# Attention scores as direct fp32 matmuls on the raw keys, with the bf16 split of queries and keys removed

A Trainium2 kernel in raw Bass, reviewed for correctness before it was run.

## The reference

~~~python
import numpy as np
import jax
import jax.numpy as jnp
def _softmax(x, axis=-1):
    return jax.nn.softmax(x, axis=axis)
def _gelu(x):
    return jax.nn.gelu(x, approximate=True)
def _silu(x):
    return jax.nn.silu(x)
def _sigmoid(x):
    return jax.nn.sigmoid(x)
def _layernorm(x, axis=-1, eps=1e-05):
    m = jnp.mean(x, axis=axis, keepdims=True)
    v = jnp.var(x, axis=axis, keepdims=True)
    return (x - m) / jnp.sqrt(v + eps)
def _scatter_add(tgt, idx, src, axis=0):
    return tgt.at[idx].add(src)
def _segment_sum(src, seg, n):
    return jax.ops.segment_sum(src, seg, n)
kernel_name = 'mk_flamingo_gated_d1_seqx_r2_8a8de3'
def setup_inputs(seed: int=0):
    np.random.seed(seed)
    _w = jnp.asarray
    def _rec_inputs():
        import jax
        import jax.numpy as jnp
        _rk = jax.random.key(seed)
        x = -0.0003929 + 0.9999 * jax.random.normal(jax.random.fold_in(_rk, 1), (8, 224, 2048), jnp.float32)
        _lenS = 224 - jax.random.randint(jax.random.fold_in(_rk, 7), (8,), 0, max(1, 224 // 4) + 1, jnp.int32)
        _lenS2 = 750 - jax.random.randint(jax.random.fold_in(_rk, 8), (8,), 0, max(1, 750 // 4) + 1, jnp.int32)
        _ctx_1024P = jax.random.normal(jax.random.fold_in(_rk, 11), (8, 16, 512), jnp.float32)
        _ctx_1024c = jax.random.dirichlet(jax.random.fold_in(_rk, 511), 0.3 * jnp.ones((16,), jnp.float32), (8, 750))
        _ctx_1024t = jnp.einsum('bsk,bkd->bsd', _ctx_1024c, _ctx_1024P)
        _ctx_1024t = _ctx_1024t * jax.lax.rsqrt(jnp.mean(jnp.square(_ctx_1024t)) + 1e-12) * 0.953939
        ctx_1024 = -1.39393e-06 + 0.999914 * (_ctx_1024t + 0.3 * jax.random.normal(jax.random.fold_in(_rk, 611), (8, 750, 512), jnp.float32))
        _validS = jnp.arange(224)[None, :] < _lenS[:, None]
        _validS2 = jnp.arange(750)[None, :] < _lenS2[:, None]
        _causal = jnp.tril(jnp.ones((224, 224), dtype=bool))
        mask_SxS2_ff0 = jnp.where(jnp.ones((224, 750), dtype=bool), 0.0, -1000000000.0).astype(jnp.float32)
        _g = jax.random.normal(jax.random.fold_in(_rk, 9001), (2, 1), jnp.float32)
        _g = jnp.sign(_g) * jnp.maximum(jnp.abs(_g), 1.0) + (_g == 0) * 1.0
        g_xattn = _g[0]
        g_ffn = _g[1]
        return (x, ctx_1024, mask_SxS2_ff0, g_xattn, g_ffn)
    x, ctx_1024, mask_SxS2_ff0, g_xattn, g_ffn = _rec_inputs()
    def _L0_xattn_setup():
        import math
        import jax, jax.numpy as jnp
        import numpy as np
        N_HEADS = 32
        N_KV_HEADS = 8
        N_REP = N_HEADS // N_KV_HEADS
        HEAD_DIM = 2048 // N_HEADS
        key = jax.random.key(seed)
        kq, kk, kv = jax.random.split(key, 3)
        B, S, T = (2, 1024, 1024)
        q = jax.random.normal(kq, (B, S, N_HEADS * HEAD_DIM), dtype=jnp.float32)
        k = jax.random.normal(kk, (B, T, N_KV_HEADS * HEAD_DIM), dtype=jnp.float32)
        v = jax.random.normal(kv, (B, T, N_KV_HEADS * HEAD_DIM), dtype=jnp.float32)
        mask = jnp.zeros((S, T), dtype=jnp.float32)
        return {'q': q, 'k': k, 'v': v, 'start_pos': 0, 'mask': mask}
    _L0_xattn_all = _L0_xattn_setup()
    _L0_xattn_in = {k: v for k, v in _L0_xattn_all.items() if k in ()}
    del _L0_xattn_all
    def _L0_ffn_setup():
        import jax, jax.numpy as jnp
        import numpy as np
        HID, BOT, RDIM, NSLOT, K, VB = (2048, 64, 48, 512, 8, 128)
        TAU_LOW, TAU_HIGH, EARLY_EXIT = (0.5, 2.0, 0.05)
        def _uncertainty(h, Wu1, bu1, Wu2, bu2):
            var = jnp.var(h, axis=-1)
            log_var = jnp.log1p(var)
            norm_var = log_var / (jnp.mean(log_var) + 1e-06)
            learned = (jax.nn.gelu(h @ Wu1.T + bu1) @ Wu2.T + bu2)[..., 0]
            return jnp.clip(norm_var * 0.5 + jax.nn.sigmoid(learned) * 2.5, 0.0, 5.0)
        key = jax.random.key(seed)
        ks = jax.random.split(key, 12)
        B, S = (2, 1024)
        return {'hidden_states': jax.random.normal(ks[0], (B, S, HID), dtype=jnp.float32), 'Wq': jax.random.normal(ks[1], (BOT, HID), dtype=jnp.float32) / np.sqrt(HID), 'Wr': jax.random.normal(ks[2], (RDIM, BOT), dtype=jnp.float32) / np.sqrt(BOT), 'aux_keys': jax.random.normal(ks[3], (NSLOT, BOT), dtype=jnp.float32) * 0.01, 'aux_values': jax.random.normal(ks[4], (NSLOT, HID), dtype=jnp.float32) * 0.02, 'Wvd': jax.random.normal(ks[5], (VB, HID), dtype=jnp.float32) * 0.1 / np.sqrt(HID), 'Wvu': jax.random.normal(ks[6], (HID, VB), dtype=jnp.float32) * 0.1 / np.sqrt(VB), 'Wu1': jax.random.normal(ks[7], (HID // 4, HID), dtype=jnp.float32) / np.sqrt(HID), 'bu1': jnp.zeros((HID // 4,), dtype=jnp.float32), 'Wu2': jax.random.normal(ks[8], (1, HID // 4), dtype=jnp.float32) * 0.01, 'bu2': jnp.zeros((1,), dtype=jnp.float32), 'gate_w1': jnp.float32(0.5), 'gate_bias': jnp.float32(-1.0), 'log_rel': jnp.zeros((NSLOT,), dtype=jnp.float32)}
    _L0_ffn_all = _L0_ffn_setup()
    _L0_ffn_in = {k: v for k, v in _L0_ffn_all.items() if k in ('Wq', 'Wr', 'aux_keys', 'aux_values', 'Wvd', 'Wvu', 'Wu1', 'bu1', 'Wu2', 'bu2', 'gate_w1', 'gate_bias', 'log_rel')}
    del _L0_ffn_all
    return {'x': x, 'ctx_1024': ctx_1024, 'mask_SxS2_ff0': mask_SxS2_ff0, 'g_xattn': g_xattn, 'g_ffn': g_ffn, 'L0_ffn_Wq': _L0_ffn_in['Wq'], 'L0_ffn_Wr': _L0_ffn_in['Wr'], 'L0_ffn_aux_keys': _L0_ffn_in['aux_keys'], 'L0_ffn_aux_values': _L0_ffn_in['aux_values'], 'L0_ffn_Wvd': _L0_ffn_in['Wvd'], 'L0_ffn_Wvu': _L0_ffn_in['Wvu'], 'L0_ffn_Wu1': _L0_ffn_in['Wu1'], 'L0_ffn_bu1': _L0_ffn_in['bu1'], 'L0_ffn_Wu2': _L0_ffn_in['Wu2'], 'L0_ffn_bu2': _L0_ffn_in['bu2'], 'L0_ffn_gate_w1': _L0_ffn_in['gate_w1'], 'L0_ffn_gate_bias': _L0_ffn_in['gate_bias'], 'L0_ffn_log_rel': _L0_ffn_in['log_rel']}
def reference(x, ctx_1024, mask_SxS2_ff0, g_xattn, g_ffn, L0_ffn_Wq, L0_ffn_Wr, L0_ffn_aux_keys, L0_ffn_aux_values, L0_ffn_Wvd, L0_ffn_Wvu, L0_ffn_Wu1, L0_ffn_bu1, L0_ffn_Wu2, L0_ffn_bu2, L0_ffn_gate_w1, L0_ffn_gate_bias, L0_ffn_log_rel):
    import jax
    import jax.numpy as jnp
    def _L0_xattn_ref(q, k, v, start_pos, mask):
        import math
        import jax, jax.numpy as jnp
        import numpy as np
        N_HEADS = 32
        N_KV_HEADS = 8
        N_REP = N_HEADS // N_KV_HEADS
        HEAD_DIM = 2048 // N_HEADS
        b, s, _ = q.shape
        t = k.shape[1]
        xq = q.reshape(b, s, N_KV_HEADS, N_REP, HEAD_DIM)
        xk = k.reshape(b, t, N_KV_HEADS, HEAD_DIM)
        xv = v.reshape(b, t, N_KV_HEADS, HEAD_DIM)
        scores = jnp.einsum('bsgrd,btgd->bgrst', xq, xk) / math.sqrt(HEAD_DIM)
        scores = scores + mask
        probs = jax.nn.softmax(scores.astype(jnp.float32), axis=-1).astype(q.dtype)
        out = jnp.einsum('bgrst,btgd->bsgrd', probs, xv)
        return out.reshape(b, s, N_HEADS * HEAD_DIM)
    def _L0_ffn_ref(hidden_states, Wq, Wr, aux_keys, aux_values, Wvd, Wvu, Wu1, bu1, Wu2, bu2, gate_w1, gate_bias, log_rel):
        import jax, jax.numpy as jnp
        import numpy as np
        HID, BOT, RDIM, NSLOT, K, VB = (2048, 64, 48, 512, 8, 128)
        TAU_LOW, TAU_HIGH, EARLY_EXIT = (0.5, 2.0, 0.05)
        def _uncertainty(h, Wu1, bu1, Wu2, bu2):
            var = jnp.var(h, axis=-1)
            log_var = jnp.log1p(var)
            norm_var = log_var / (jnp.mean(log_var) + 1e-06)
            learned = (jax.nn.gelu(h @ Wu1.T + bu1) @ Wu2.T + bu2)[..., 0]
            return jnp.clip(norm_var * 0.5 + jax.nn.sigmoid(learned) * 2.5, 0.0, 5.0)
        query = hidden_states @ Wq.T
        rq = query @ Wr.T
        rk = aux_keys @ Wr.T
        router_scores = jnp.einsum('bsr,nr->bsn', rq, rk) / np.sqrt(RDIM) + log_rel
        top_scores, top_idx = jax.lax.top_k(router_scores, K)
        sel_keys = aux_keys[top_idx]
        attn = jnp.einsum('bsd,bskd->bsk', query, sel_keys) / np.sqrt(BOT) + log_rel[top_idx]
        w = jax.nn.softmax(attn, axis=-1)
        sel_vals = aux_values[top_idx]
        aux_out = jnp.einsum('bsk,bskh->bsh', w, sel_vals)
        aux_out = aux_out @ Wvd.T @ Wvu.T
        u = _uncertainty(hidden_states, Wu1, bu1, Wu2, bu2)
        u_norm = jnp.clip((u - TAU_LOW) / (TAU_HIGH - TAU_LOW), 0.0, 1.0)
        gate = jax.nn.sigmoid(gate_w1 * u_norm + gate_bias)
        gate = jnp.where(gate < EARLY_EXIT, 0.0, gate)
        return hidden_states + gate[..., None] * aux_out
    x = x + jnp.tanh(g_xattn[0]) * _L0_xattn_ref(_layernorm(x, axis=-1), ctx_1024, ctx_1024, 0, mask_SxS2_ff0)
    x = x + jnp.tanh(g_ffn[0]) * _L0_ffn_ref(_layernorm(x, axis=-1), L0_ffn_Wq, L0_ffn_Wr, L0_ffn_aux_keys, L0_ffn_aux_values, L0_ffn_Wvd, L0_ffn_Wvu, L0_ffn_Wu1, L0_ffn_bu1, L0_ffn_Wu2, L0_ffn_bu2, L0_ffn_gate_w1, L0_ffn_gate_bias, L0_ffn_log_rel)
    return x
_drawn_inputs = setup_inputs
def setup_inputs(seed=0):
    import zlib
    import numpy as np
    out = dict(_drawn_inputs(seed))
    spreads = {'mask_SxS2_ff0': (0.0, 0.8), 'L0_ffn_bu1': (0.0, 0.8), 'L0_ffn_log_rel': (0.0, 0.8)}
    factors = {'L0_ffn_Wq': 8.0,
     'L0_ffn_Wr': 8.0,
     'L0_ffn_aux_keys': 8.0,
     'L0_ffn_aux_values': 8.0,
     'L0_ffn_Wvd': 8.0,
     'L0_ffn_Wvu': 8.0,
     'L0_ffn_Wu1': 8.0,
     'L0_ffn_Wu2': 8.0}
    for name, (base, spread) in spreads.items():
        noise = np.random.default_rng([zlib.crc32(name.encode()), seed]).standard_normal(out[name].shape)
        drawn = base * np.exp(spread * noise) if base else spread * noise
        out[name] = jnp.asarray(drawn.astype(out[name].dtype))
    for name, factor in factors.items():
        out[name] = (out[name] * factor).astype(out[name].dtype)
    return out
~~~

## The kernel before

This version passed the check below.

Parts that the change does not touch are left out, as marked.

~~~python
from contextlib import ExitStack
import concourse.bass as bass
from concourse import mybir
ALU = mybir.AluOpType
ACT = mybir.ActivationFunctionType
AX = mybir.AxisListType
F32 = mybir.dt.float32
BF16 = mybir.dt.bfloat16
BATCH, SEQ, HID = 8, 224, 2048
CTX, CDIM = 750, 512
HEADS, KV = 32, 8
REP = HEADS // KV
D = HID // HEADS
HALF = SEQ // 2
NCH = 6
TC = CTX // NCH
GROUPS = BATCH * KV
NHALF = 2 * GROUPS
PAIRS = GROUPS // 2
PER_PAIR = 2 * 2 * REP
PAIRS_A_BATCH = PAIRS // BATCH
GW = REP * D
EPS = 1e-5
BOT, RDIM, NSLOT, TOPK, VB, F1 = 64, 48, 512, 8, 128, HID // 4
KC = HID // 128
FFN_TILES = 2 * BATCH
ROWS = BATCH * SEQ
TAU_LOW, TAU_HIGH, EARLY_EXIT = 0.5, 2.0, 0.05
ARENA = 19280
STAGE_SLOTS = 3
V2_TURNS = {(0, 3): range(0, 2), (1, 0): range(2, 5), (1, 1): range(5, 8)}
GATE_EXP = 11
GATE_BASE = 19
def high(ap):
    return ap.bitcast(BF16)[..., 1::2]
def flamingo_block(nc, x, k_t, v_rows, mask, g_x, av_t, wvd_t, w1_t, wq_t, wr, keys_t, log_rel, b1, w2, wvu_t, scalars, out):
    with ExitStack() as ctx:
        def sb(name, shape, dt=F32):
            return ctx.enter_context(nc.sbuf_tensor(name, shape, dt))
        def pb(name, shape):
            return ctx.enter_context(nc.psum_tensor(name, shape, F32))
        def sem(name):
            return ctx.enter_context(nc.semaphore(name))
# ... lines 44 to 54 left out
        arena = sb("arena", [128, ARENA])
        used = {"attention": 0, "ffn": 0}
        def carve(phase, shape, dt=F32):
            words = 1
            for n in shape[1:]:
                words *= n
            words = words * (2 if dt == BF16 else 4) // 4
            at = used[phase]
            used[phase] = at + words
            assert used[phase] <= ARENA, (phase, used[phase])
            ap = arena[0:shape[0], at:at + words]
            ap = ap.bitcast(BF16) if dt == BF16 else ap
            if len(shape) == 3:
                ap = ap.rearrange("p (a b) -> p a b", a=shape[1])
            elif len(shape) == 4:
                ap = ap.rearrange("p (a b c) -> p a b c", a=shape[1], b=shape[2])
            elif len(shape) == 5:
                ap = ap.rearrange("p (a b c d) -> p a b c d", a=shape[1], b=shape[2], c=shape[3])
            return ap
        mask_sb = carve("attention", [HALF, 2, CTX])
        k_raw = carve("attention", [128, 2, CTX])
        k_hi = carve("attention", [128, 2, CTX], BF16)
        k_lo = carve("attention", [128, 2, CTX], BF16)
        v_raw = carve("attention", [TC, 2, NCH, D])
        v_hi = carve("attention", [TC, 2, NCH, D + 1], BF16)
        v_lo = carve("attention", [TC, 2, NCH, D], BF16)
        q_rows = carve("attention", [HALF, 2, REP, 2, D])
        q_t = carve("attention", [128, 2, REP * HALF], BF16)
        s_sb = carve("attention", [HALF, 4, CTX])
        row_max = carve("attention", [HALF, 4, 1])
        p_sb = carve("attention", [TC, 4, NCH * HALF])
        p_lo = carve("attention", [TC, 4, NCH * HALF], BF16)
        r_den = carve("attention", [HALF, 2, REP])
        w1_hi = carve("ffn", [128, KC, F1], BF16)
        w1_lo = carve("ffn", [128, KC, F1], BF16)
        wq_cat = carve("ffn", [128, KC, 2 * BOT], BF16)
        h_rows = carve("ffn", [HALF, 2, 2 * GW])
        h_hi = carve("ffn", [128, 4, 4, HALF], BF16)
        h_lo = carve("ffn", [128, 4, 4, HALF], BF16)
        keys_aug = carve("ffn", [128, NSLOT])
        rk_aug = carve("ffn", [128, NSLOT])
        v2 = carve("ffn", [128, 4, VB])
        b1_rows = carve("ffn", [HALF, F1])
        w2_rows = carve("ffn", [HALF, F1])
        stage_at = used["ffn"]
        z_all = carve("ffn", [128, 2 * BATCH * HALF])
# ... lines 101 to 110 left out
        z_cur = arena[:, HID:HID + 2 * HALF].rearrange("p (h c) -> p h c", h=2)
        assert used["attention"] <= stage_at
        stage = arena[:, stage_at:stage_at + 2 * 4 * F1].rearrange("p (s k n) -> p s k n", s=2, k=4)
        slots = arena[:, stage_at:stage_at + STAGE_SLOTS * (2 * NSLOT + 2 * VB)].rearrange("p (s n) -> p s n", s=STAGE_SLOTS)
# ... lines 115 to 136 left out
        psum = pb("psum", [128, 8, 512])
        score_ps = psum[:, 0:4, :].rearrange("p (s c) n -> p s c n", s=2)
        tr_ps = psum[:, 4:6, :]
        mix_ps = psum[:, 6:8, :]
        consts_set = sem("consts_set")
        ident_ready = sem("ident_ready")
        paddings_set = sem("paddings_set")
        gx_loaded = sem("gx_loaded")
        gx_tanh = sem("gx_tanh")
        x_first = [sem(f"x_first{i}") for i in range(PAIRS_A_BATCH)]
        x_next = sem("x_next")
        mask_loaded = sem("mask_loaded")
        norm_summed = sem("norm_summed")
        meanvar_done = sem("meanvar_done")
        window_copied = sem("window_copied")
        rstd_done = sem("rstd_done")
        veps_done = sem("veps_done")
        norm_set = sem("norm_set")
        k_loaded = [sem("k_loaded0"), sem("k_loaded1")]
        v_loaded = [sem("v_loaded0"), sem("v_loaded1")]
        k_hi_done = sem("k_hi_done")
        k_split = sem("k_split")
        v_hi_done = sem("v_hi_done")
        v_split = sem("v_split")
        q_staged = sem("q_staged")
        q_turned = sem("q_turned")
        q_hi_done = sem("q_hi_done")
        q_split = sem("q_split")
        scored = sem("scored")
        wait_over = sem("wait_over")
        maxed = sem("maxed")
        shifted_v = sem("shifted_v")
        shifted_a = sem("shifted_a")
        turned = sem("turned")
        exped = sem("exped")
        p_split = sem("p_split")
        mixed = sem("mixed")
        den_done = sem("den_done")
        x_added = sem("x_added")
        out_stored = sem("out_stored")
        stage_loaded = [sem("stage_loaded0"), sem("stage_loaded1")]
        weights_loaded = sem("weights_loaded")
        rows_loaded = sem("rows_loaded")
        rel_loaded = sem("rel_loaded")
        v2_loaded = [sem(f"v2_loaded{i}") for i in range(STAGE_SLOTS)]
        v2_ready = sem("v2_ready")
# ... lines 183 to 229 left out
        def shifts_on_act(k):
            return k % 2 == 1
        def sweep(eng, step, ahead=None):
            for k in range(-8, 0):
                step(0, k, False)
# ... lines 235 to 253 left out
        def from_tile(b, i, first):
            return not isinstance(b, int) or 2 * b + i >= first
        def rows_of(b, i):
            flat = x_sb[:, bass.ds(b * (2 * HID) + i // 2 * (2 * HID), 2 * HID)]
# ... lines 258 to 265 left out
        def _(sp):
            for i in (0, 2):
                sp.dma_start(pair_of_x(i), x_rows(i)).then_inc(x_first[i], 16)
            def load(pair, u):
                g = count(pair, 2, u)
                for part in range(2):
                    sp.dma_start(k_raw[D * part:D * part + D, u, :], k_t[bass.ds(g, 1)].rearrange("o d t -> (o d) t")).then_inc(k_loaded[u], 16)
                sp.dma_start(v_raw[:, u], v_rows[bass.ds(g, 1)].rearrange("o p (c d) -> (o p) c d", c=NCH)).then_inc(v_loaded[u], 16)
            load(0, 0)
            load(0, 1)
            sp.dma_start(pair_of_x(PAIRS_A_BATCH), x_rows(PAIRS_A_BATCH)).then_inc(x_next, 16)
            for i in range(2):
                sp.dma_start(stage[:, i], w1_t[i]).then_inc(stage_loaded[i], 16)
            for dst, src in ((wr_t[0:BOT], wr), (scal, scalars)):
                sp.dma_start(dst[:], src).then_inc(small_loaded, 16)
            for first, end in ((1, PAIRS - PAIRS_A_BATCH), (PAIRS - PAIRS_A_BATCH, PAIRS)):
                with sp.Fori(first, end) as pair:
                    if end < PAIRS:
                        sp.wait_ge(x_next, count(pair, 16, 0))
                        sp.dma_start(pair_of_x(pair + PAIRS_A_BATCH), x_rows(pair + PAIRS_A_BATCH)).then_inc(x_next, 16)
                    for u in range(2):
                        sp.wait_ge(k_split, count(pair, 2, u - 1))
                        sp.wait_ge(v_split, count(pair, 2, u - 1))
                        load(pair, u)
            sp.wait_ge(x_added, NHALF)
            sp.dma_start(keys_aug[0:BOT, :], keys_t).then_inc(weights_loaded, 16)
            sp.dma_start(wq_raw, wq_t).then_inc(weights_loaded, 16)
            sp.dma_start(b1_rows, b1).then_inc(rows_loaded, 16)
            sp.dma_start(w2_rows, w2).then_inc(rows_loaded, 16)
            for i in range(2, 4):
                sp.wait_ge(w1_split, i - 1)
                sp.dma_start(stage[:, i % 2], w1_t[i]).then_inc(stage_loaded[i % 2], 16)
            sp.wait_ge(pads_set, 1)
            sp.dma_start(keys_aug[BOT:BOT + 1, :], log_rel).then_inc(rel_loaded, 16)
            sp.dma_start(rk_aug[BOT:BOT + 1, :], log_rel).then_inc(rel_loaded, 16)
            sp.wait_ge(w1_split, 4)
            for i in range(KC // 2):
                if i >= STAGE_SLOTS:
                    sp.wait_ge(v2_piece, i - STAGE_SLOTS + 1)
                slot = i % STAGE_SLOTS
# ... lines 306 to 315 left out
        def _(pool):
# ... lines 317 to 325 left out
            root(-1)
            def step(pair, k, last):
                n = k + 2
                if n >= 0 and not (last and n >= PER_PAIR):
                    pool.wait_ge(exped, count(pair, 16, n + 1))
                    pool.tensor_tensor(p_lo[:, n % 4, :], p_sb[:, n % 4, :], high(p_sb[:, n % 4, :]),
                                       ALU.subtract).then_inc(p_split, 1)
                if k in (-7, 2, 10):
                    g = (k + 7) // 8 if k > 0 else 0
                    if not (last and g >= 2):
                        pool.wait_ge(v_hi_done, count(pair, 2, g + 1))
                        pool.tensor_tensor(v_lo[:, g % 2], v_raw[:, g % 2], v_hi[:, g % 2, :, 0:D],
                                           ALU.subtract).then_inc(v_split, 1)
            sweep(pool, step, lambda pair, k: root(pair) if k == 7 else None)
            pool.memset(half2[:, :], -0.5).then_inc(consts_set, 1)
            pool.memset(ones[:, :], 1.0).then_inc(ones_set, 1)
            pool.wait_ge(consts_set, 3)
            def norm(b, i):
                if in_range(b, i + 1):
                    pool.wait_ge(ve2_done, count(b, 2, i + 2))
                    if from_tile(b, i, 0):
                        pool.wait_ge(h_staged, count(b, 8, 4 * i + 4))
                    pool.tensor_tensor(rs2[:, :], ve2[:, :], half2[:, :], ALU.pow).then_inc(rs2_done, 1)
            sweep_tiles(pool, norm)
        @block.scalar
        def _(act):
            act.dma_start(tanh_gx[:, :], g_x).then_inc(gx_loaded, 16)
            for i in (1, 3):
                act.dma_start(pair_of_x(i), x_rows(i)).then_inc(x_first[i], 16)
            act.dma_start(mask_sb[:, :, :], mask).then_inc(mask_loaded, 16)
            act.wait_ge(gx_loaded, 16)
            act.activation(tanh_gx[:, :], tanh_gx[:, :], ACT.Tanh).then_inc(gx_tanh, 1)
            def step(pair, k, last):
                h = {-7: 0, -3: 1}.get(k, (k - 2) // 4 + 2 if k >= 0 and k % 4 == 3 else None)
                if h is not None and not (last and h >= 4):
                    act.wait_ge(q_turned, count(pair, 4, h + 1))
                    act.activation(q_t[:, h % 2, :], mix_ps[:, (h + 1) % 2, 0:REP * HALF], ACT.Copy).then_inc(q_hi_done, 1)
                if k in (-8, 1, 9):
                    g = (k + 7) // 8 if k > 0 else 0
                    if not (last and g >= 2):
                        u = g % 2
                        act.wait_ge(k_loaded[u], count(pair, 32, 32 * (g // 2 + 1)))
                        if k > 0:
                            act.wait_ge(scored, count(pair, 16, 8 * g - 8))
                        act.activation(k_hi[:, u, :], k_raw[:, u, :], ACT.Copy).then_inc(k_hi_done, 1)
                        act.wait_ge(v_loaded[u], count(pair, 16, 16 * (g // 2 + 1)))
                        if k > 0:
                            act.wait_ge(mixed, count(pair, 4, 2 * g - 2))
                        if k < 0:
                            act.wait_ge(paddings_set, 1)
                        act.activation(v_hi[:, u, :, 0:D], v_raw[:, u], ACT.Copy).then_inc(v_hi_done, 1)
                n = k + 3
                if shifts_on_act(n) and n >= 0 and not (last and n >= PER_PAIR):
                    act.wait_ge(maxed, count(pair, 16, n + 1))
                    act.activation(s_sb[:, n % 4, :], s_sb[:, n % 4, :], ACT.Identity, bias=row_max[:, n % 4, :],
                                   scale=-1.0).then_inc(shifted_a, 1)
                n = k + 2
                if n >= 0 and not (last and n >= PER_PAIR):
                    act.wait_ge(turned, count(pair, 16, n + 1))
                    act.activation(p_sb[:, n % 4, :].rearrange("p (a c) -> p a c", a=2),
                                   tr_ps[0:TC, :, 0:NCH // 2 * HALF], ACT.Exp,
                                   scale=-1.0 if shifts_on_act(n) else 1.0).then_inc(exped, 1)
            sweep(act, step)
            act.wait_ge(x_added, NHALF)
            for i in range(4):
                act.wait_ge(stage_loaded[i % 2], 16 * (1 + i // 2))
                act.activation(w1_hi[:, 4 * i:4 * i + 4, :], stage[:, i % 2], ACT.Copy).then_inc(w1_hi_done, 1)
                if i == 1:
                    act.wait_ge(weights_loaded, 32)
                    act.activation(wq_cat[:, :, 0:BOT], wq_raw, ACT.Copy).then_inc(wq_hi_done, 1)
                    act.wait_ge(rk_summed, 1)
                    act.wait_ge(pads_set, 1)
                    act.activation(keys_aug[0:BOT, :], keys_aug[0:BOT, :], ACT.Copy, scale=float(BOT) ** -0.5).then_inc(tables_ready, 1)
                    act.activation(rk_aug[0:RDIM, :], psum[0:RDIM, 5, :], ACT.Copy, scale=float(RDIM) ** -0.5).then_inc(tables_ready, 1)
            def ffn(b, i):
                for j in range(4):
                    if in_range(b, i + 1):
# ... lines 403 to 405 left out
                        act.activation(h_hi[:, j], psum[:, j % 2, 0:4 * HALF].rearrange("p (k n) -> p k n", k=4),
                                       ACT.Copy).then_inc(h_hi_done, 1)
                    if in_range(b, i - 1) and j == 0:
                        act.wait_ge(rq_summed, count(b, 2, i))
                        act.activation(rq_aug[0:RDIM, :], psum[0:RDIM, 5, 0:HALF], ACT.Copy).then_inc(rq_ready, 1)
                    if in_range(b, i - 2) and j == 1:
                        act.wait_ge(z_summed, count(b, 2, i - 1))
                        act.activation(z_all[:, bass.ds(b * (2 * HALF) + (i - 2) * HALF, HALF)],
                                       psum[:, 6, 0:HALF], ACT.Copy).then_inc(z_ready, 1)
                    if isinstance(b, int) and 2 * b + i == 1 and j == 1:
                        act.wait_ge(v2_piece, KC // 2)
                        act.activation(v2, psum[:, 6, :].rearrange("p (m n) -> p m n", m=4), ACT.Copy).then_inc(v2_ready, 1)
                    if in_range(b, i - 1) and j == 3:
                        act.wait_ge(selected, count(b, 2, i))
                        act.activation(w_rows, logits, ACT.Exp, bias=neg_top[:, :], accum_out=w_sum[:, :]).then_inc(weighed, 1)
                        act.wait_ge(w_turned, count(b, 2, i))
                        act.activation(w_t, psum[:, 6, 0:4 * HALF].rearrange("p (m n) -> p m n", m=4), ACT.Copy).then_inc(w_t_ready, 1)
                if in_range(b, i):
                    act.wait_ge(quarter_summed, count(b, 8, 4 * i + 4))
                    act.activation(q_tmp, psum[BOT:2 * BOT, 3, 0:HALF], ACT.Copy).then_inc(q_half, 1)
                    act.wait_ge(preact_done, count(b, 2, i + 1))
                    act.activation(g_rows, g_rows, ACT.Gelu_apprx_tanh).then_inc(gelu_done, 1)
# ... lines 428 to 437 left out
            def base(b, i):
                at = count(b, 2 * HALF, i * HALF)
                if not isinstance(b, int) or b > 0:
                    act.wait_ge(aux_summed, b * 2 + i - 1)
                act.activation(z_cur[:, i, :], z_all[:, bass.ds(at, HALF)], ACT.Copy).then_inc(z_copied, 1)
                act.activation(rows_of(b, i), rows_of(b, i), ACT.Identity, bias=gate[:, 9, bass.ds(b * 2 + i, 1)],
                               scale=gate[:, 8, bass.ds(b * 2 + i, 1)]).then_inc(base_done, 1)
            for i in range(2):
                base(0, i)
            with act.Fori(1, BATCH) as b:
                for i in range(2):
                    base(b, i)
        @block.tensor
        def _(pe):
            pe.wait_ge(ident_ready, 1)
            def turn_q(pair, h):
                pe.wait_ge(q_staged, count(pair, 4, h + 1))
                if not isinstance(pair, int) or 4 * pair + h >= 3:
                    pe.wait_ge(x_added, count(pair, 4, h - 2))
                for r in range(REP):
                    mm = pe.transpose(mix_ps[:, (h + 1) % 2, r * HALF:(r + 1) * HALF],
                                      q_rows[:, h % 2, r].rearrange("p a d -> p (a d)"), ident[0:HALF, 0:HALF])
                mm.then_inc(q_turned, 1)
            def score(pair, n):
                h, u = n // 4, n // 8 % 2
                if n % 8 == 0:
                    pe.wait_ge(k_split, count(pair, 2, n // 8 + 1))
                if n % 4 == 0:
                    pe.wait_ge(q_split, count(pair, 4, h + 1))
                if not isinstance(pair, int) or n >= 2:
                    pe.wait_ge(maxed, count(pair, 16, n - 1))
                q = q_t[:, h % 2, (n % 4) * HALF:(n % 4 + 1) * HALF]
                for i, part in enumerate((k_hi, k_lo)):
                    for c in range(2):
                        mm = pe.matmul(score_ps[0:HALF, n % 2, c, 0:CTX // 2], q,
                                       part[:, u, c * (CTX // 2):(c + 1) * (CTX // 2)], start=(i == 0), stop=(i == 1))
                mm.then_inc(scored, 1)
            def turn(pair, n):
                if shifts_on_act(n):
                    pe.wait_ge(shifted_a, count(pair, 8, n // 2 + 1))
                else:
                    pe.wait_ge(shifted_v, count(pair, 8, n // 2 + 1))
                if not isinstance(pair, int) or n >= 1:
                    pe.wait_ge(exped, count(pair, 16, n))
                for c in range(NCH):
                    at = c % 3 * HALF
                    mm = pe.transpose(tr_ps[0:TC, c // 3, at:at + HALF], s_sb[:, n % 4, c * TC:(c + 1) * TC],
                                      ident[0:HALF, 0:HALF])
                mm.then_inc(turned, 1)
            def mix(pair, n, last):
                h, u = n // 4, n // 8 % 2
                if n % 8 == 0:
                    pe.wait_ge(v_split, count(pair, 2, n // 8 + 1))
                if n % 4 == 0 and not (last and h + 1 >= 4):
                    pe.wait_ge(q_split, count(pair, 4, h + 2))
                pe.wait_ge(p_split, count(pair, 16, n + 1))
                at = n % 4 * (D + 1)
                for c in range(NCH):
                    hi = high(p_sb[:, n % 4, c * HALF:(c + 1) * HALF])
                    lo = p_lo[:, n % 4, c * HALF:(c + 1) * HALF]
                    pe.matmul(mix_ps[0:HALF, h % 2, at:at + D + 1], hi, v_hi[:, u, c, :],
                              start=(c == 0), stop=False, skip_group_check=True)
                    pe.matmul(mix_ps[0:HALF, h % 2, at:at + D], hi, v_lo[:, u, c, :],
                              start=False, stop=False, skip_group_check=True)
                    mm = pe.matmul(mix_ps[0:HALF, h % 2, at:at + D + 1], lo, v_hi[:, u, c, :],
                                   start=False, stop=(c == NCH - 1), skip_group_check=True)
                if n % 4 == 3:
                    mm.then_inc(mixed, 1)
            def step(pair, k, last):
                n = k + 4
                if n >= 0 and not (last and n >= PER_PAIR):
                    score(pair, n)
                h = {-7: 0, -6: 1}.get(k, k // 4 + 2 if k >= 0 and k % 4 == 2 else None)
                if h is not None and not (last and h >= 4):
                    turn_q(pair, h)
                n = k + 2
                if n >= 0 and not (last and n >= PER_PAIR):
                    turn(pair, n)
                if k >= 0 and not (last and k >= PER_PAIR):
                    mix(pair, k, last)
            sweep(pe, step)
            pe.wait_ge(x_added, NHALF)
            pe.wait_ge(weights_loaded, 32)
            pe.wait_ge(small_loaded, 32)
            pe.matmul(psum[0:RDIM, 5, :], wr_t[0:BOT, :], keys_aug[0:BOT, :], start=True, stop=True).then_inc(rk_summed, 1)
            def sum_v2(pieces):
                for i in pieces:
                    pe.wait_ge(v2_loaded[i % STAGE_SLOTS], 32 * (1 + i // STAGE_SLOTS))
                    for kk in range(2):
                        for m in range(4):
                            mm = pe.matmul(psum[:, 6, m * 128:(m + 1) * 128], av_stage[:, i % STAGE_SLOTS, kk, m * 128:(m + 1) * 128],
                                           wvd_stage[:, i % STAGE_SLOTS, kk, :], start=(i == 0 and kk == 0 and m == 0),
                                           stop=(i == KC // 2 - 1 and kk == 1), skip_group_check=True)
                    mm.then_inc(v2_piece, 1)
            def turn_h(b, i, j):
                pe.wait_ge(h_staged, count(b, 8, 4 * i + j + 1))
                if from_tile(b, i, 1) or j >= 2:
                    pe.wait_ge(h_split, count(b, 8, 4 * i + j - 1))
                for k in range(4):
                    mm = pe.transpose(psum[:, j % 2, k * HALF:(k + 1) * HALF],
                                      h_rows[:, j % 2, k * 128:(k + 1) * 128], ident[0:HALF, 0:HALF])
                mm.then_inc(h_turned, 1)
            def sum_quarter(b, i, j):
                pe.wait_ge(h_split, count(b, 8, 4 * i + j + 1))
# ... lines 542 to 554 left out
                for kk in range(4):
                    k = 4 * j + kk
                    for n, h in enumerate((h_hi, h_lo)):
                        mm = pe.matmul(psum[:, 3, 0:HALF], wq_cat[:, k, :], h[:, j, kk, :], start=(k == 0 and n == 0),
                                       stop=(k == KC - 1 and n == 1))
                mm.then_inc(quarter_summed, 1)
            def ffn(b, i):
                for j in range(4):
# ... lines 563 to 568 left out
                    if in_range(b, i - 1) and j == 0:
                        pe.wait_ge(q_ready, count(b, 2, i))
                        if from_tile(b, i, 2):
                            pe.wait_ge(selected, count(b, 2, i - 1))
                        pe.matmul(psum[0:RDIM, 5, 0:HALF], wr_t[:, :], q_aug, start=True, stop=True).then_inc(rq_summed, 1)
                    if in_range(b, i - 2) and j == 0:
                        pe.wait_ge(w_t_ready, count(b, 2, i - 1))
                        if isinstance(b, int):
                            pe.wait_ge(v2_ready, 1)
                        for m in range(4):
                            mm = pe.matmul(psum[:, 6, 0:HALF], v2[:, m, :], w_t[:, m, :], start=(m == 0), stop=(m == 3))
                        mm.then_inc(z_summed, 1)
                    if in_range(b, i - 1) and j == 1:
                        pe.wait_ge(rq_ready, count(b, 2, i))
# ... lines 583 to 585 left out
                        pe.matmul(psum[0:HALF, 4, :], rq_aug, rk_aug, start=True, stop=True)
                        pe.matmul(psum[0:HALF, 5, :], q_aug, keys_aug, start=True, stop=True).then_inc(routed, 1)
                    if in_range(b, i - 1) and j == 3:
                        pe.wait_ge(weighed, count(b, 2, i))
# ... lines 590 to 593 left out
                        for m in range(4):
                            mm = pe.transpose(psum[:, 6, m * HALF:(m + 1) * HALF], w_rows[:, m * 128:(m + 1) * 128],
                                              ident[0:HALF, 0:HALF])
                        mm.then_inc(w_turned, 1)
            pe.wait_ge(paddings_set, 2)
            sweep_tiles(pe, ffn)
            pe.wait_ge(gate_v, 2)
            pe.wait_ge(ones_set, 1)
            pe.matmul(psum[0:HALF, 0, 0:1], ones[:, :], gate[:, 2, 0:1], start=True, stop=True).then_inc(mean_summed, 1)
            pe.wait_ge(gate_v, GATE_BASE)
            pe.wait_ge(wvu_loaded, 16)
            def aux(b, i):
# ... lines 606 to 608 left out
                for n in range(4):
                    mm = pe.matmul(psum[0:HALF, 4 * i + n, :], z_cur[:, i, :], wvu[:, n * 512:(n + 1) * 512], start=True, stop=True)
                mm.then_inc(aux_summed, 1)
            for i in range(2):
                aux(0, i)
# ... lines 614 to 617 left out
        def _(dve):
# ... lines 619 to 632 left out
            def norm_eps(pair):
                dve.wait_ge(meanvar_done, count(pair, 2, 4))
                dve.tensor_scalar(veps[:, :], meanvar[:, :, 1], EPS, None, ALU.add).then_inc(veps_done, 1)
                dve.tensor_copy(ln_mean[:, bass.ds(pair + PAIRS_A_BATCH, 1), :].rearrange("p o h -> p (o h)"), meanvar[:, :, 0]).then_inc(norm_set, 1)
            def norm_scale(pair):
                dve.wait_ge(rstd_done, count(pair, 1, 2))
                dve.tensor_scalar(ln_scale[:, bass.ds(pair + PAIRS_A_BATCH, 1), :].rearrange("p o h -> p (o h)"), rstd[:, :],
                                  float(D) ** -0.5, None, ALU.mult).then_inc(norm_set, 1)
            for i in range(PAIRS_A_BATCH):
                dve.wait_ge(x_first[i], 16)
# ... lines 643 to 662 left out
            def stage_q(pair, h):
                if not isinstance(pair, int) or h >= 2:
                    dve.wait_ge(q_turned, count(pair, 4, h - 1))
                slot = (pair + h // 4) // PAIRS_A_BATCH * PAIRS_A_BATCH + PAIRS_A_BATCH - 1
                at = count(pair, 4 * GW, h * GW)
                mcol = ln_mean[:, :, :].rearrange("p a h -> p (a h)")[:, bass.ds(slot * 2 + h % 2, 1)]
                scol = ln_scale[:, :, :].rearrange("p a h -> p (a h)")[:, bass.ds(slot * 2 + h % 2, 1)]
                dve.tensor_scalar(q_rows[:, h % 2], x_sb[:, bass.ds(at, GW)].rearrange("p (r d) -> p r d", r=REP).unsqueeze(2).broadcast_to([HALF, REP, 2, D]),
                                  mcol, scol, ALU.subtract, ALU.mult).then_inc(q_staged, 1)
            def add_mix(pair, h):
                o = mix_ps[0:HALF, h % 2, 0:REP * (D + 1)].rearrange("p (r e) -> p r e", r=REP)
                dve.wait_ge(mixed, count(pair, 4, h + 1))
                dve.reciprocal(r_den[:, 0, :], o[:, :, D]).then_inc(den_done, 1)
                dve.wait_ge(den_done, count(pair, 8, 2 * h + 1))
                dve.tensor_scalar(r_den[:, 1, :], r_den[:, 0, :], tanh_gx[:, 0:1], None, ALU.mult).then_inc(den_done, 1)
                dve.wait_ge(den_done, count(pair, 8, 2 * h + 2))
                for r in range(REP):
                    xs = x_sb[:, bass.ds(count(pair, 4 * GW, h * GW + r * D), D)]
                    ins = dve.scalar_tensor_tensor(xs, o[:, r, 0:D], r_den[:, 1, r:r + 1], xs, ALU.mult, ALU.add)
                ins.then_inc(x_added, 1)
            def step(pair, k, last):
                h = {-8: 0, -7: 1}.get(k, k // 4 + 2 if k >= 0 and k % 4 == 1 else None)
                if h is not None and not (last and h >= 4):
                    stage_q(pair, h)
                h = {-6: 0, -3: 1}.get(k, (k - 2) // 4 + 2 if k >= 0 and k % 4 == 3 else None)
                if h is not None and not (last and h >= 4):
                    dve.wait_ge(q_hi_done, count(pair, 4, h + 1))
                    dve.tensor_tensor(q_t[D:2 * D, h % 2, :], mix_ps[D:2 * D, (h + 1) % 2, 0:REP * HALF],
                                      q_t[D:2 * D, h % 2, :], ALU.subtract).then_inc(q_split, 1)
                if k in (-8, 2, 10):
                    g = (k + 7) // 8 if k > 0 else 0
                    if not (last and g >= 2):
                        dve.wait_ge(k_hi_done, count(pair, 2, g + 1))
                        dve.tensor_tensor(k_lo[:, g % 2, :], k_raw[:, g % 2, :], k_hi[:, g % 2, :],
                                          ALU.subtract).then_inc(k_split, 1)
                n = k + 4
                if n >= 0 and not (last and n >= PER_PAIR):
                    wait_alone(scored, count(pair, 16, n + 1))
                    dve.tensor_tensor_reduce(
                        s_sb[:, n % 4, :].rearrange("p (a c) -> p a c", a=2), score_ps[0:HALF, n % 2, :, 0:CTX // 2],
                        mask_sb[:, n // 4 % 2, :].rearrange("p (a c) -> p a c", a=2), 1.0, -3.4e38,
                        ALU.add, ALU.max, row_max[:, n % 4, :]).then_inc(maxed, 1)
                n = k + 3
                if not shifts_on_act(n) and n >= 0 and not (last and n >= PER_PAIR):
                    dve.wait_ge(maxed, count(pair, 16, n + 1))
                    dve.tensor_scalar(s_sb[:, n % 4, :], s_sb[:, n % 4, :], row_max[:, n % 4, :], None,
                                      ALU.subtract).then_inc(shifted_v, 1)
                if k >= 0 and k % 4 == 3:
                    add_mix(pair, k // 4) if not (last and k >= PER_PAIR) else None
            sweep(dve, step, ahead)
            dve.wait_ge(x_added, NHALF)
            dve.memset(keys_aug[BOT:128, :], 0.0)
            dve.memset(rk_aug[:, :], 0.0).then_inc(pads_set, 1)
            def split_w1(i):
                dve.wait_ge(w1_hi_done, i + 1)
                dve.tensor_tensor(w1_lo[:, 4 * i:4 * i + 4, :], stage[:, i % 2], w1_hi[:, 4 * i:4 * i + 4, :],
                                  ALU.subtract).then_inc(w1_split, 1)
            def stats_of(b, i):
                rows = rows_of(b, i)
# ... lines 722 to 726 left out
                dve.wait_ge(mv2_done, count(b, 2, i + 1))
                dve.tensor_scalar(ve2[:, :], mv2[:, 1:2], EPS, None, ALU.add).then_inc(ve2_done, 1)
                dve.tensor_copy(mean_all[:, bass.ds(b * 2 + i, 1)], mv2[:, 0:1])
                dve.tensor_copy(var_all[:, bass.ds(b * 2 + i, 1)], mv2[:, 1:2])
                dve.wait_ge(rs2_done, count(b, 2, i + 1))
                dve.tensor_copy(rstd_all[:, bass.ds(b * 2 + i, 1)], rs2[:, :])
            def stage_h(b, i, j):
# ... lines 734 to 736 left out
                dve.tensor_scalar(h_rows[:, j % 2, :].rearrange("p (g c) -> p g c", g=2), rows[:, 2 * j:2 * j + 2, :],
                                  mv2[:, 0:1], rs2[:, :], ALU.subtract, ALU.mult).then_inc(h_staged, 1)
            def ffn(b, i):
                first = isinstance(b, int) and i < 0
                if first:
# ... lines 742 to 744 left out
                    dve.wait_ge(wq_hi_done, 1)
                    dve.tensor_tensor(wq_cat[:, :, BOT:2 * BOT], wq_raw, wq_cat[:, :, 0:BOT], ALU.subtract).then_inc(wq_split, 1)
                    dve.wait_ge(wq_split, 1)
                    stage_h(b, 0, 0)
                    stage_h(b, 0, 1)
                for j in range(4):
                    if in_range(b, i + 1):
                        dve.wait_ge(h_hi_done, count(b, 8, 4 * (i + 1) + j + 1))
                        dve.tensor_tensor(h_lo[:, j], psum[:, j % 2, 0:4 * HALF].rearrange("p (k n) -> p k n", k=4), h_hi[:, j],
                                          ALU.subtract).then_inc(h_split, 1)
                        if j < 2:
                            stage_h(b, i + 1, j + 2)
# ... lines 757 to 775 left out
                    if in_range(b, i - 1) and j == 2:
# ... lines 777 to 787 left out
                        dve.wait_ge(logits_done, count(b, 2, i))
                        dve.tensor_reduce(neg_top[:, :], logits, AX.X, ALU.max, negate=True).then_inc(selected, 1)
                    if in_range(b, i - 1) and j == 3:
                        dve.wait_ge(weighed, count(b, 2, i))
                        dve.tensor_copy(wsum_all[:, bass.ds(b * 2 + i - 1, 1)], w_sum[:, :])
                if in_range(b, i):
                    dve.wait_ge(q_half, count(b, 2, i + 1))
                    dve.tensor_tensor(q_aug[0:BOT, :], psum[0:BOT, 3, 0:HALF], q_tmp, ALU.add).then_inc(q_ready, 1)
                    if isinstance(b, int) and 2 * b + i == 0:
                        dve.wait_ge(rows_loaded, 32)
                    dve.tensor_tensor(g_rows, psum[0:HALF, 2 if i % 2 == 0 else 7, :], b1_rows, ALU.add).then_inc(preact_done, 1)
            sweep_tiles(dve, ffn)
            steps = [0]
# ... lines 801 to 850 left out
_OUT = (BATCH, SEQ, HID)
def kernel(**inputs):
# ... lines 853 to 879 left out
    for name, v in laid.items():
        v = _np.ascontiguousarray(v)
        arrays[f"in_{name}"] = v
        args.append(nc.dram_tensor(f"in_{name}", v.shape, _mybir.dt.from_np(v.dtype), kind="ExternalInput").ap())
    o = nc.dram_tensor("out_0", (BATCH, HALF, KV, 2, GW), F32, kind="ExternalOutput").ap()
# ... lines 885 to 889 left out
~~~

## The change

The change drops the bf16 high and low parts of the queries and keys and computes each score tile with one fp32 matmul per context half. It uses the two copies of q and k that already lie on partitions 0-63 and 64-127: the first half of the context runs on the lower row group and the second half on the upper one, each into its own PSUM bank. This removes a ScalarE copy and two VectorE subtractions, along with their semaphores, and frees arena space. TensorE now waits on the key load itself, and the next key load waits on `scored`.

~~~diff
--- before.py
+++ after.py
@@ -72,15 +72,13 @@
                 ap = ap.rearrange("p (a b c d) -> p a b c d", a=shape[1], b=shape[2], c=shape[3])
             return ap
         mask_sb = carve("attention", [HALF, 2, CTX])
         k_raw = carve("attention", [128, 2, CTX])
-        k_hi = carve("attention", [128, 2, CTX], BF16)
-        k_lo = carve("attention", [128, 2, CTX], BF16)
         v_raw = carve("attention", [TC, 2, NCH, D])
         v_hi = carve("attention", [TC, 2, NCH, D + 1], BF16)
         v_lo = carve("attention", [TC, 2, NCH, D], BF16)
         q_rows = carve("attention", [HALF, 2, REP, 2, D])
-        q_t = carve("attention", [128, 2, REP * HALF], BF16)
+        q_t = carve("attention", [128, 2, REP * HALF])
         s_sb = carve("attention", [HALF, 4, CTX])
         row_max = carve("attention", [HALF, 4, 1])
         p_sb = carve("attention", [TC, 4, NCH * HALF])
         p_lo = carve("attention", [TC, 4, NCH * HALF], BF16)
@@ -153,16 +151,13 @@
         veps_done = sem("veps_done")
         norm_set = sem("norm_set")
         k_loaded = [sem("k_loaded0"), sem("k_loaded1")]
         v_loaded = [sem("v_loaded0"), sem("v_loaded1")]
-        k_hi_done = sem("k_hi_done")
-        k_split = sem("k_split")
         v_hi_done = sem("v_hi_done")
         v_split = sem("v_split")
         q_staged = sem("q_staged")
         q_turned = sem("q_turned")
-        q_hi_done = sem("q_hi_done")
-        q_split = sem("q_split")
+        q_copied = sem("q_copied")
         scored = sem("scored")
         wait_over = sem("wait_over")
         maxed = sem("maxed")
         shifted_v = sem("shifted_v")
@@ -283,9 +278,9 @@
                     if end < PAIRS:
                         sp.wait_ge(x_next, count(pair, 16, 0))
                         sp.dma_start(pair_of_x(pair + PAIRS_A_BATCH), x_rows(pair + PAIRS_A_BATCH)).then_inc(x_next, 16)
                     for u in range(2):
-                        sp.wait_ge(k_split, count(pair, 2, u - 1))
+                        sp.wait_ge(scored, count(pair, 16, 8 * u - 8))
                         sp.wait_ge(v_split, count(pair, 2, u - 1))
                         load(pair, u)
             sp.wait_ge(x_added, NHALF)
             sp.dma_start(keys_aug[0:BOT, :], keys_t).then_inc(weights_loaded, 16)
@@ -358,17 +353,13 @@
             def step(pair, k, last):
                 h = {-7: 0, -3: 1}.get(k, (k - 2) // 4 + 2 if k >= 0 and k % 4 == 3 else None)
                 if h is not None and not (last and h >= 4):
                     act.wait_ge(q_turned, count(pair, 4, h + 1))
-                    act.activation(q_t[:, h % 2, :], mix_ps[:, (h + 1) % 2, 0:REP * HALF], ACT.Copy).then_inc(q_hi_done, 1)
+                    act.activation(q_t[:, h % 2, :], mix_ps[:, (h + 1) % 2, 0:REP * HALF], ACT.Copy).then_inc(q_copied, 1)
                 if k in (-8, 1, 9):
                     g = (k + 7) // 8 if k > 0 else 0
                     if not (last and g >= 2):
                         u = g % 2
-                        act.wait_ge(k_loaded[u], count(pair, 32, 32 * (g // 2 + 1)))
-                        if k > 0:
-                            act.wait_ge(scored, count(pair, 16, 8 * g - 8))
-                        act.activation(k_hi[:, u, :], k_raw[:, u, :], ACT.Copy).then_inc(k_hi_done, 1)
                         act.wait_ge(v_loaded[u], count(pair, 16, 16 * (g // 2 + 1)))
                         if k > 0:
                             act.wait_ge(mixed, count(pair, 4, 2 * g - 2))
                         if k < 0:
@@ -460,18 +451,17 @@
                 mm.then_inc(q_turned, 1)
             def score(pair, n):
                 h, u = n // 4, n // 8 % 2
                 if n % 8 == 0:
-                    pe.wait_ge(k_split, count(pair, 2, n // 8 + 1))
+                    pe.wait_ge(k_loaded[u], count(pair, 32, 32))
                 if n % 4 == 0:
-                    pe.wait_ge(q_split, count(pair, 4, h + 1))
+                    pe.wait_ge(q_copied, count(pair, 4, h + 1))
                 if not isinstance(pair, int) or n >= 2:
                     pe.wait_ge(maxed, count(pair, 16, n - 1))
-                q = q_t[:, h % 2, (n % 4) * HALF:(n % 4 + 1) * HALF]
-                for i, part in enumerate((k_hi, k_lo)):
-                    for c in range(2):
-                        mm = pe.matmul(score_ps[0:HALF, n % 2, c, 0:CTX // 2], q,
-                                       part[:, u, c * (CTX // 2):(c + 1) * (CTX // 2)], start=(i == 0), stop=(i == 1))
+                for c in range(2):
+                    mm = pe.matmul(score_ps[0:HALF, n % 2, c, 0:CTX // 2],
+                                   q_t[c * D:(c + 1) * D, h % 2, (n % 4) * HALF:(n % 4 + 1) * HALF],
+                                   k_raw[c * D:(c + 1) * D, u, c * (CTX // 2):(c + 1) * (CTX // 2)], start=True, stop=True)
                 mm.then_inc(scored, 1)
             def turn(pair, n):
                 if shifts_on_act(n):
                     pe.wait_ge(shifted_a, count(pair, 8, n // 2 + 1))
@@ -488,9 +478,9 @@
                 h, u = n // 4, n // 8 % 2
                 if n % 8 == 0:
                     pe.wait_ge(v_split, count(pair, 2, n // 8 + 1))
                 if n % 4 == 0 and not (last and h + 1 >= 4):
-                    pe.wait_ge(q_split, count(pair, 4, h + 2))
+                    pe.wait_ge(q_copied, count(pair, 4, h + 2))
                 pe.wait_ge(p_split, count(pair, 16, n + 1))
                 at = n % 4 * (D + 1)
                 for c in range(NCH):
                     hi = high(p_sb[:, n % 4, c * HALF:(c + 1) * HALF])
@@ -683,19 +673,8 @@
             def step(pair, k, last):
                 h = {-8: 0, -7: 1}.get(k, k // 4 + 2 if k >= 0 and k % 4 == 1 else None)
                 if h is not None and not (last and h >= 4):
                     stage_q(pair, h)
-                h = {-6: 0, -3: 1}.get(k, (k - 2) // 4 + 2 if k >= 0 and k % 4 == 3 else None)
-                if h is not None and not (last and h >= 4):
-                    dve.wait_ge(q_hi_done, count(pair, 4, h + 1))
-                    dve.tensor_tensor(q_t[D:2 * D, h % 2, :], mix_ps[D:2 * D, (h + 1) % 2, 0:REP * HALF],
-                                      q_t[D:2 * D, h % 2, :], ALU.subtract).then_inc(q_split, 1)
-                if k in (-8, 2, 10):
-                    g = (k + 7) // 8 if k > 0 else 0
-                    if not (last and g >= 2):
-                        dve.wait_ge(k_hi_done, count(pair, 2, g + 1))
-                        dve.tensor_tensor(k_lo[:, g % 2, :], k_raw[:, g % 2, :], k_hi[:, g % 2, :],
-                                          ALU.subtract).then_inc(k_split, 1)
                 n = k + 4
                 if n >= 0 and not (last and n >= PER_PAIR):
                     wait_alone(scored, count(pair, 16, n + 1))
                     dve.tensor_tensor_reduce(
~~~

## The check

The check is the build for the chip, then a run in the instruction-level simulator with its race detector on. The run must end, and the outputs must be finite and agree with the reference within bounds. The ways it can end:

A. it passes
B. a data race: two accesses to the same memory (SBUF, PSUM or DRAM) that nothing orders, a PSUM bank conflict among them
C. a semaphore race: a wait that different increments can meet, or an increment or clear that is not ordered with a wait and can change what the wait sees
D. deadlock or hang: instructions wait on each other for ever, whether the build finds the cycle, the simulator stops, or the run times out
E. NaN or inf turns up in an output or on the way
F. wrong values: finite, but they differ from the reference by more than the check allows
G. a read of memory that was never written or still holds another tile's data, or an access out of bounds
H. the build refuses the kernel: no space, an operand or instruction that the hardware rules do not allow, or a check of the builder such as low-precision accumulation
I. the chip stops the program with an error

## The review, before the run

**Arena and shapes.** `k_hi` and `k_lo` release 750 words each, and `q_t` grows from 448 to 896, so the attention phase shrinks by 1052 words. Both arena asserts still hold. The copies of q and k are duplicated over the two partition halves, so `q_t[c * D:(c + 1) * D, ...]` and `k_raw[c * D:(c + 1) * D, ...]` hold the same head data. K is 64 at partition 0 or 64, M is 112 and N is 375, which fits one bank. The two row groups write banks `2*(n%2)` and `2*(n%2)+1`, so they do not collide. All 128 partitions of `q_t` are written before use.

**Numerics.** fp32 replaces a four-term bf16 split, so accuracy does not get worse.

**`q_t` and `mix_ps`.** The ACT copy waits on `q_turned`. The transpose for head h+2 follows every score of head h in PE order, so overwriting the slot is safe. `mix` waits for `q_copied` at h+2, and that copy is now the only reader of the turned q in the bank. `turn_q` keeps its `x_added` wait. These are safe.

**Key reload, write after read.** SP waits `scored >= count(pair, 16, 8 * u - 8)`. For pair p+1, u=0, that is 16p+8, so all eight scores that read slot 0 in pair p are done. For u=1 it is 16p+16. Both are right.

**Key load, read after write.** This place deserves the least trust: `pe.wait_ge(k_loaded[u], count(pair, 32, 32))`.
- `score` runs at `n = k + 4`. The prologue issues n = 0..3 for pair 0, and the loop body of pair p issues n = 4..19.
- n = 16..19 therefore belong to pair p+1, and the test `n % 8 == 0` fires at n=8 and n=16 in each trip.
- At n=8, u=1 and the wait is `k_loaded[1] >= 32p+32`. That is load (p,1), as needed.
- At n=16, u=0 and the tile is the first of pair p+1. It needs load (p+1,0), a total of 32p+64. The line waits for 32p+32, which load p already supplied.
- The old code carried the carry-over term: ACT waited `32 * (g // 2 + 1)` with g=2, and PE waited `k_split` at `n // 8 + 1`.

With p=0, PE at k=12 waits for 32. It observed that value before n=0, so the wait is empty. It then reads `k_raw[:, 0]`, which SP's two DMAs for pair 1 rewrite any time after `scored >= 8`.

**Is there another order?** No other instruction waits on `k_loaded` any more. PE does follow `v_loaded[0]` for pair 1: ACT waits for it at k=9, before an exp whose `exped` PE needs. That load is a different DMA, issued after the key DMAs on the same queue. The Trainium skill's "DMA: Bandwidth & Descriptors" says that completion is not FIFO per issuing engine and that only the full semaphore count shows that a DMA's data has landed. The kernel's `sp.wait_ge(x_next, ...)` before each new x load follows the same discipline. So nothing orders the key write with the matmul read.

The load is issued about eight steps ahead of its use, so simulated values would probably be right. The race detector should still report the unordered pair.

A second symptom comes later. In pair 1, n=16 waits for 64 while load (2,0) may already be incrementing the same semaphore. The DMA writes of loads (1,0) and (2,0) into the same slot are also unordered. The data race on `k_raw` in pair 0 comes first.

**Deadlock.** The wait is too weak, not too strong. The removed semaphores have no remaining users in the lines shown. No cycle was found.

Chances: A 7%, B 78%, C 8%, D 1%, E 1%, F 2%, G 1%, H 2%, I 0%.

Forecast: B

## The result

The version failed with a data race.

~~~text
RaceCondition: Single-core race (core 0)
READ(arena) without proper synchronization with prior op WRITE(arena) that updates k_loaded0 to 48, but this READ only waited on k_loaded0 >= 32. The prior op is SDMA packets on HWDGE queue of SP (qSPDynamicHW) engines 0,1,2,3,4,5,6,7,8,9,10,11,12,13,14,15 (#14 on engine 0).
Prior Instruction I-98 :  SP DMACopy out=[dt.float32@arena_set+1500:[[19280, 64], [1, 750]], R64[SP_bcreg0_lo:SP_bcreg0_hi]] in=[dt.float32@in_k_t_set:R[SP_tmp_96][[750, 64], [1, 750]], R64[SP_bcreg0_lo:SP_bcreg0_hi]] queue=qSPDynamicHW mode=Copy oob_is_err=True cce_op=AluOpType.bypass single_packet=False ant_dge_precooked=False  update:S[k_loaded0]+=16
Current Instruction I-1447 :  PE Matmult wait:S[maxed]>=R[PE_tmp_1444] out=[dt.float32@psum_set:[[4096, 112], [1, 375]]] in=[dt.float32@arena_set+1500:[[19280, 64], [1, 375]], dt.float32@arena_set+5566:[[19280, 64], [1, 112]]] start_tensor_calc=True stop_tensor_calc=True tile_size=(64, 128) tile_position=(0, 0) 
  Fil
~~~

## The repair

A later version passed the same check. Against the failing version:

~~~diff
--- before.py
+++ after.py
@@ -446,19 +446,19 @@
                 if not isinstance(pair, int) or 4 * pair + h >= 3:
                     pe.wait_ge(x_added, count(pair, 4, h - 2))
                 for r in range(REP):
                     mm = pe.transpose(mix_ps[:, (h + 1) % 2, r * HALF:(r + 1) * HALF],
                                       q_rows[:, h % 2, r].rearrange("p a d -> p (a d)"), ident[0:HALF, 0:HALF])
                 mm.then_inc(q_turned, 1)
             def score(pair, n):
                 h, u = n // 4, n // 8 % 2
                 if n % 8 == 0:
-                    pe.wait_ge(k_loaded[u], count(pair, 32, 32))
+                    pe.wait_ge(k_loaded[u], count(pair, 32, 32 * (n // 16 + 1)))
                 if n % 4 == 0:
                     pe.wait_ge(q_copied, count(pair, 4, h + 1))
                 if not isinstance(pair, int) or n >= 2:
                     pe.wait_ge(maxed, count(pair, 16, n - 1))
                 for c in range(2):
                     mm = pe.matmul(score_ps[0:HALF, n % 2, c, 0:CTX // 2],
                                    q_t[c * D:(c + 1) * D, h % 2, (n % 4) * HALF:(n % 4 + 1) * HALF],
                                    k_raw[c * D:(c + 1) * D, u, c * (CTX // 2):(c + 1) * (CTX // 2)], start=True, stop=True)
                 mm.then_inc(scored, 1)
~~~

## Why

The fault is the new wait in `score`:

`pe.wait_ge(k_loaded[u], count(pair, 32, 32))`

**Which tile.** TensorE scores tile `n = k + 4`. The prologue `for k in range(-8, 0): step(0, k, False)` therefore issues n = 0..3. A trip over k = 0..15 then issues n = 4..19, and n = 16..19 belong to the next pair. The test `if n % 8 == 0` fires at n = 0 in the prologue and at n = 8 and n = 16 in a trip. At n = 16, `u = n // 8 % 2` is 0, so the wait falls on `k_loaded[0]`.

**The arithmetic.** Each `load` puts two DMAs of 16 on `k_loaded[u]`, one per partition half. After load(0, 0) the count is 32; the two key DMAs of load(1, 0) take it to 48 and then 64. At n = 16 of the trip for pair 0, the tile needs the keys of pair 1, so the right value is 64. The line asks for 32. Load (0, 0) already met that before n = 0, so the wait holds nothing back.

**The message agrees.** The write is an SP DMA into 64 partitions at `arena_set+1500`. `mask_sb` takes the first 1500 words, so this is `k_raw` slot 0, lower half. It brings `k_loaded0` to 48, so it is the first key DMA of load(1, 0).

The read is a 64-row matmul at `arena_set+1500`, with its stationary operand at 5566. The carve sizes put `q_t` at 5566, so h % 2 and n % 4 are both 0, and `k_raw` slot 0 gives u = 0. That leaves n = 0 or n = 16. The matmul also waits on `maxed` through a register, which n = 0 in the prologue does not, so it is n = 16. "Only waited on k_loaded0 >= 32" is `count(0, 32, 32)`.

**Why the earlier version was ordered.** At k = 9, g is 2, and ScalarE waited for `32 * (g // 2 + 1)` = 64 before `k_hi`. TensorE inherited this through `k_split`. When the wait moved to TensorE, the `g // 2` term was lost.

**The repair.** It changes one line: `32 * (n // 16 + 1)`.
- n = 0 and n = 8 still add 32.
- n = 16 adds 64, so pair 0 waits for 64 and pair p for 32p + 64.

This is a cure. TensorE now waits until both DMAs of the load it reads have fully counted. The value is also unambiguous: load(2, 0) waits for `scored >= 24`, which needs scores that TensorE issues only after this wait. So no increment of load(2, 0) can help to reach 64.

Everything else in the change stayed as it was and passed with the repaired line: `q_copied`, the `scored` gate on the reload, the two row groups and the fp32 products.

**Not settled.** The run stopped at the first race, so it is not shown whether the values read were stale. The same defect on partitions 64-127, and on later pairs, follows from the code but was not reported.

## On a chip

Yes, it could do harm: no wait that TensorE follows covers the whole key load, so it could multiply keys that are partly old if the load for the next pair landed late, giving finite but wrong scores. This rests on the code and on the Trainium skill's "DMA: Bandwidth & Descriptors", where completion is not FIFO per issuing engine and a DMA's data is known to have landed at its full semaphore count. The load goes out about eight score tiles before its use, so it may usually arrive in time; how often it would not was not run.

## The review in hindsight

The forecast was right, and the tool named the same pair of accesses. The deciding step was to follow n past the end of the pair: "At n=16, u=0 and the tile is the first of pair p+1. It needs load (p+1,0), a total of 32p+64. The line waits for 32p+32." Comparing this with the removed ScalarE wait, `32 * (g // 2 + 1)` at g = 2, showed exactly which term had gone missing.

The second useful step was to ask whether another path ordered the two accesses. The review found that TensorE does follow `v_loaded[0]` for the next pair, and rightly refused to count it. The later symptom it described, load (2,0) incrementing while a tile waits for 64, fits the code but did not come up in the run. No real flaw shows.

## What to carry to other kernels

When a wait moves from one engine to another, rewrite its value for the new engine's own lead over the loop: a software-pipelined body that runs a few tiles ahead uses some tiles of the next trip, and their waits need the next trip's count. Test each threshold at the first index that wraps, here n = 16, and compare it with the total after the load that the tile reads. A wait that an earlier wait in the same stream already met orders nothing. A later DMA on the same queue that runs on fewer of the DMA engines is no substitute: by the Trainium skill's "DMA: Bandwidth & Descriptors", completion is not FIFO per issuing engine, so wait for the full count of the DMA in question.
